# A change to a kernel

A Trainium2 kernel in raw Bass. Each change is traced through the code before it is run; then its result is given, and at the end why.

## The inputs

From the reference program:

~~~python
kernel_name = 'mk_xattn_ffn_d4_seqx_r8_e29c04'
~~~

The reference program's inputs, by name, type and shape:

~~~text
x: float32 [4, 512, 128]
ctx_1024: float32 [4, 77, 128]
mask_1x1xSxS2_fk1: float32 [1, 1, 512, 77]
mask_BxS2_bk1: bool [4, 77]
L0_xattn_Wq: float32 [128, 128]
L0_xattn_bq: float32 [128]
L0_xattn_Wk: float32 [128, 128]
L0_xattn_bk: float32 [128]
L0_xattn_Wv: float32 [128, 128]
L0_xattn_bv: float32 [128]
L0_xattn_Wo: float32 [128, 128]
L0_xattn_bo: float32 [128]
L0_ffn_gate_w: float32 [8, 128]
L0_ffn_w_up: float32 [8, 256, 128]
L0_ffn_w_down: float32 [8, 128, 256]
L0_ffn_expert_bias: float32 [8]
L1_xattn_Wq: float32 [128, 1024]
L1_xattn_Wkv: float32 [128, 2048]
L1_xattn_Wout: float32 [1024, 128]
L1_xattn_bout: float32 [128]
L1_ffn_gate_w: float32 [8, 128]
L1_ffn_gate_b: float32 [8]
L1_ffn_w1: float32 [8, 512, 128]
L1_ffn_b1: float32 [8, 512]
L1_ffn_w2: float32 [8, 128, 512]
L1_ffn_b2: float32 [8, 128]
L2_xattn_Wq: float32 [128, 1024]
L2_xattn_Wkv: float32 [128, 2048]
L2_xattn_Wo: float32 [1024, 128]
L2_xattn_bo: float32 [128]
L2_ffn_w1_w: float32 [512, 128]
L2_ffn_w1_s: float32 [512]
L2_ffn_w2_w: float32 [512, 128]
L2_ffn_w2_s: float32 [512]
L2_ffn_h1_w: float32 [512, 512]
L2_ffn_h1_s: float32 [512]
L2_ffn_h2_w: float32 [512, 512]
L2_ffn_h2_s: float32 [512]
L2_ffn_w3_w: float32 [128, 512]
L2_ffn_w3_s: float32 [128]
L3_xattn_Wq: float32 [128, 512]
L3_xattn_Wk: float32 [128, 512]
L3_xattn_Wv: float32 [128, 512]
L3_xattn_Wo: float32 [512, 128]
L3_xattn_bo: float32 [128]
L3_ffn_centroids: float32 [8, 128]
L3_ffn_w1: float32 [8, 128, 512]
L3_ffn_b1: float32 [8, 512]
L3_ffn_w2: float32 [8, 512, 128]
L3_ffn_b2: float32 [8, 128]
L3_ffn_gamma: float32 [8, 128]
L3_ffn_beta: float32 [8, 128]
~~~

## The kernel

This version passes the check below. Parts that the changes do not touch are left out, as marked.

~~~python
from contextlib import ExitStack
import numpy as np
import concourse.bass as bass
from concourse import mybir
F32 = mybir.dt.float32
F32R = mybir.dt.float32r
I32 = mybir.dt.int32
U32 = mybir.dt.uint32
U8 = mybir.dt.uint8
ALU = mybir.AluOpType
ACT = mybir.ActivationFunctionType
AX = mybir.AxisListType.X
P = 128
NT = 16
KEYS = 77
NB = 4
BK = NB * KEYS
NE = 8
EROWS = 2048 + P
SPARE = NE * EROWS
EPS = 1e-5
class Engine:
    def __init__(self, name, e, sem):
        self.name, self.e, self.sem, self.n, self.seen = name, e, sem, 0, {}
    def wait(self, *tokens):
        for t in tokens:
            if t is not None and self.seen.get(id(t[0]), 0) < t[1]:
                self.seen[id(t[0])] = t[1]
                self.e.wait_ge(*t)
    def do(self, fn, *tokens):
        self.wait(*tokens)
        self.n += 1
        fn(self.e).then_inc(self.sem, 1)
        return self.sem, self.n
    def quiet(self, fn, *tokens):
        self.wait(*tokens)
        fn(self.e)
class Dmas:
    def __init__(self, sems):
        self.sems, self.n = sems, 0
    def start(self, eng, fn, *tokens):
        k, r = self.n % len(self.sems), self.n // len(self.sems)
        self.n += 1
        sem = self.sems[k]
        if r:
            eng.wait((sem, 16 * r))
        eng.wait(*tokens)
        fn(eng.e).then_inc(sem, 16)
        return sem, 16 * (r + 1)
def program(nc, D, O):
    with ExitStack() as ctx:
        body(nc, ctx, D, O)
def body(nc, ctx, D, O):
    def sb(name, shape, dt=F32):
        return ctx.enter_context(nc.sbuf_tensor("s_" + name, shape, dt))
    def sem(name):
        return ctx.enter_context(nc.semaphore(name))
    pe, dve, act, pool, sp = (
        Engine(n, e, sem("done_" + n)) for n, e in (("pe", nc.tensor), ("dve", nc.vector), ("act", nc.scalar),
                                                    ("pool", nc.gpsimd), ("sp", nc.sync)))
    loads = {}
    load_sems = Dmas([sem(f"ld{i}") for i in range(72)])
# ... lines 63 to 68 left out
    bank = [ctx.enter_context(nc.psum_tensor(f"bank{i}", [P, 512], F32))[:, :] for i in range(8)]
    free = [None] * 8
    turn = {}
    def take(name, banks):
        k = turn.get(name, -1) + 1
        turn[name] = k
        return banks[k % len(banks)]
    top = [-(-nc.sbuf_base // 64) * 64]
    def put(name, shape, dt=F32, at=None):
        n = int(np.prod(shape[1:])) * (1 if dt == U8 else 4)
        o = top[0] if at is None else at
        if at is None:
            top[0] += -(-n // 32) * 32
        t = nc.alloc_sbuf_tensor_at("s_" + name, shape, dt, offset=o)
        return t[tuple(slice(None) for _ in shape)]
    x = put("x", [P, NT, P])
    xn = put("xn", [P, NT, P])
    ident = put("ident", [P, P])
    tri = put("tri", [P, P])
    ones = put("ones", [P, P])
    hmask = put("hmask", [P, 16])
    iota8 = put("iota8", [P, 8])
    iotar = put("iotar", [P, 16])
    iotaj = put("iotaj", [P, 39])
    ebase = put("ebase", [P, 8])
    ctxT = put("ctxT", [P, BK])
    b1T = put("b1T", [P, 32])
    b2bc = put("b2bc", [P, NE * P])
    gT = put("gT", [P, 3, 8])
    gb = put("gb", [P, 2, 8])
    bo = put("bo", [P, 4, P])
    bcol = put("bcol", [P, 3])
    s3bc = put("s3bc", [P, P])
    scol = put("scol", [P, 4, 4])
    gamT = put("gamT", [P, 8])
    betT = put("betT", [P, 8])
    mk0 = put("mk0", [P, 4, KEYS])
    mku = put("mku", [P, BK], U8)
    mk2 = put("mk2", [P, NB, KEYS])
    zero = put("zero", [P, P])
    stat = [put(f"stat{i}", [P, 16]) for i in range(9)]
    bsts = [put(f"bst{k}", [P, 4, 6]) for k in range(2)]
    bags = [put(f"bag{k}", [P, 4, 2]) for k in range(2)]
    nvs = [[put(f"nv{k}{i}", [P, 4]) for i in range(6)] for k in range(2)]
    ra = [put(f"ra{i}", [P, 4, 8]) for i in range(8)]
    m8 = put("m8", [P, 4, 8])
    i8 = put("i8", [P, 4, 8], U32)
    ixf = put("ixf", [P, 2, 4])
    OH = put("OH", [P, 2, NT, 8])
    POS = put("POS", [P, NT, 8])
    Sg = put("Sg", [P, 8])
    Eb = put("Eb", [P, 4, 8])
    slf = put("slf", [P, 2, 4])
    sli = put("sli", [P, 2, NT], I32)
    yli = put("yli", [P, 2, NT], I32)
    wgt = put("wgt", [P, 2, NT])
    ysf = put("ysf", [P, 2, NT])
    ytmp = put("ytmp", [P, NT, 8])
    cnt = put("cnt", [P, 8])
    cmp16 = put("cmp16", [P, 8, 16])
    cs = [put(f"cs{i}", [P, 16]) for i in range(4)]
    jt = [put(f"jt{i}", [P, 39, 8]) for i in range(3)]
    jf = [put(f"jf{i}", [P, 39]) for i in range(2)]
    je = put("je", [P, 40], I32)
    jr = put("jr", [P, 40], I32)
    tl = put("tl", [P, 8], I32)
    tlf = put("tlf", [P, 8])
    xb = [put(f"xb{i}", [P, P]) for i in range(2)]
    yg = [put(f"yg{i}", [P, P]) for i in range(8)]
    at_x = top[0]
    xq = put("xq", [P, 4, P])
    xT = [put(f"xT{i}", [P, 4, P]) for i in range(3)]
    moe1 = put("moe1", [P, 4096])
    moe2 = put("moe2", [P, 4096])
    arena = put("arena", [P, 5632])
    wk = put("wk", [P, 1024])
    wv = put("wv", [P, 1024])
    wqT = put("wqT", [P, 8, P])
    wo = put("wo", [P, 8, P])
    at_k = top[0]
    GM = put("GM", [P, 4, 512])
    VW = put("VW", [P, NB, 10, P])
    A = put("A", [P, NB, 16 * KEYS])
    at_s = top[0]
    S = [put(f"S{i}", [P, 16 * KEYS]) for i in range(3)]
    PT = [put(f"PT{i}", [P, 10, P]) for i in range(2)]
    xe = [put(f"xe{i}", [P, P]) for i in range(4)]
    xeT = [put(f"xeT{i}", [P, P]) for i in range(2)]
    yo = [put(f"yo{i}", [P, P]) for i in range(4)]
    Vbd = put("Vbd", [P, 16 * KEYS], at=at_s)
    VWT = put("VWT", [P, NB, 16 * KEYS], at=at_s)
    hs = [put(f"hs{i}", [P, 512], at=at_x + 2048 * i) for i in range(2)]
    hT = [put(f"hT{i}", [P, 512], at=at_x + 4096 + 2048 * i) for i in range(2)]
    at_a = at_s - 4 * NB * 16 * KEYS
    fa, fb = ([put(f"f{n}{i}", [P, 4, 512], at=at_a + 16384 * m + 8192 * i) for i in range(2)]
              for m, n in enumerate("ab"))
    ft = [put(f"ft{i}", [P, 512], at=at_a + 32768 + 2048 * i) for i in range(2)]
    xf = [put(f"xf{i}", [P, 4, P], at=at_k + 2048 * i) for i in range(4)]
    scratch = {}
    for L, nbk in (("L0", 39), ("L1", 23), ("L3", 23)):
        scratch[L] = (nc.dram_tensor(f"xs_{L}", [SPARE + P, P], F32, kind="Internal").ap(),
                      nc.dram_tensor(f"ys_{L}", [nbk * P, P], F32, kind="Internal").ap())
    def load(key, dst, src, *tokens, eng=None):
        loads[key] = load_sems.start(eng or sp, lambda e: e.dma_start(dst, src), *tokens)
    def v_loads(L, inner):
        load(L + "wv", wv[:, 0:inner], D[L + "_wv"], kw_free[0])
        load(L + "wo", wo[:, 0:inner // P, :], D[L + "_wo"], kw_free[0])
    def k_loads(L, inner, *wq_free):
        load(L + "wk", wk[:, 0:inner], D[L + "_wk"], kw_free[1])
        load(L + "wqT", wqT[:, 0:inner // P, :], D[L + "_wqT"], kw_free[1], *wq_free)
    load("ctxT", ctxT[:, :], D["ctxT"])
    load("L0wk", wk[:, 0:P], D["L0_wk"])
    load("bcol", bcol[:, :], D["bcol"])
    load("hmask", hmask[:, :], D["hmask"], eng=act)
    for g in range(4):
        load(f"x{g}", x[:, 4 * g:4 * g + 4, :], D["x"][:, 4 * g:4 * g + 4, :], eng=act if g % 2 else sp)
    load("ident", ident[:, :], D["ident"], eng=act)
    load("L0wv", wv[:, 0:P], D["L0_wv"])
    load("L0wqT", wqT[:, 0:1, :], D["L0_wq"])
    load("L0wo", wo[:, 0:1, :], D["L0_wo"])
    load("mk0", mk0[:, :, :], D["mk0"])
    load("mku", mku[:, :], D["mku"])
    for n, t in (("bo", bo), ("gT", gT), ("gb", gb), ("tri", tri), ("iota8", iota8), ("iotar", iotar),
                 ("iotaj", iotaj), ("ebase", ebase), ("s3bc", s3bc), ("scol", scol), ("gamT", gamT),
                 ("betT", betT)):
        load(n, t[tuple(slice(None) for _ in t.shape)], D[n])
    load("L0w1", arena[:, 0:2048], D["L0_w1"])
    load("L0w2", arena[:, 2048:4096], D["L0_w2"])
    load("L1w1", moe1[:, :], D["L1_w1"])
    load("L1w2", moe2[:, :], D["L1_w2"])
    load("L1b1T", b1T[:, :], D["L1_b1T"])
    load("L1b2", b2bc[:, :], D["L1_b2"])
    t_zero = pool.do(lambda e: e.memset(zero, 0.0))
    t_ones = pool.do(lambda e: e.memset(ones, 1.0))
    for c in cs:
        t_cs = pool.do(lambda e: e.memset(c, 0.0))
    spare_done = {}
    for L in ("L0", "L1", "L3"):
        spare_done[L] = misc_d.start(sp, lambda e: e.dma_start(scratch[L][0][SPARE:SPARE + P, :], zero), t_zero)
    t_sg0 = pool.do(lambda e: e.memset(Sg, 0.0))
    def mm(out, lhsT, rhs, start, stop):
        return lambda e: e.matmul(out, lhsT, rhs, start=start, stop=stop)
    def rep(ap, n, at):
        v = ap.unsqueeze(at)
        shape = list(v.shape)
        shape[at] = n
        return v.broadcast_to(shape)
    def flat(ap):
        return ap.rearrange("p a b -> p (a b)")
    def now(eng):
        return eng.sem, eng.n
    woven = []
    def tick(n=1, hurry=False):
        for _ in range(n):
            kinds = set()
            for entry in list(woven):
                if entry[2] in kinds:
                    continue
                kinds.add(entry[2])
                entry[1] -= 1
                if entry[1] <= 0 or hurry:
                    try:
                        entry[1] = next(entry[0]) or 1
                    except StopIteration:
                        woven.remove(entry)
    def drain(*gens):
        while woven and (not gens or any(e[0] in gens for e in woven)):
            tick(1, True)
    def weave(gen, kind="before"):
        woven.append([gen, 0, kind])
        return gen
    def run(gen, ticks=1):
        for _ in gen:
            tick(ticks)
    x_ready = [loads[f"x{g}"] for g in range(4) for _ in range(4)]
    xn_free = [[] for _ in range(4)]
    ln_last = [None, None]
    def layer_norm(src, dst, g, ready, out, k):
# ... lines 247 to 258 left out
        yield 6
        w = dve.do(lambda e: e.tensor_tensor(nv[3], nv[2], nv[2], ALU.mult), w)
        yield
        w = dve.do(lambda e: e.tensor_tensor(nv[4], nv[3], nv[0], ALU.mult), w)
        yield
        w = dve.do(lambda e: e.tensor_scalar(nv[3], nv[4], -0.5, 1.5, ALU.mult, ALU.add), w)
        yield
        w = dve.do(lambda e: e.tensor_tensor(nv[5], nv[2], nv[3], ALU.mult), w)
        yield
        for t in range(4):
            w2 = dve.do(lambda e: e.tensor_scalar(dst(4 * g + t), src(4 * g + t), bag[:, t, 0:1],
                                                  nv[5][:, t:t + 1], ALU.subtract, ALU.mult), w, *xn_free[g])
            if t % 2:
                yield
        xn_free[g] = []
        ln_last[k] = w2
        out["ln"] = w2
        yield 10
    xT_free = [None, None, None]
    xq_free = [None]
    def transposed(src, g, ready, dst, dst_free, out):
        b = take("T", (4, 5))
        for t in range(4):
            w = pe.do(lambda e: e.transpose(bank[b][:, P * t:P * t + P], src(4 * g + t), ident),
                      ready, loads["ident"], free[b])
        xn_free[g].append(w)
        w = act.do(lambda e: e.activation(flat(dst), bank[b], ACT.Copy), w, *dst_free)
        free[b] = w
        out["T"] = w
        yield 8
    a_free = [()]
    kw_free = [None, None]
    gm_free = [None]
    KB = (0, 1, 2, 3)
    s_free = [None] * 3
    pt_free = [None] * 2
    def vw_out(b, n, ts, done, cols, on_dve=False):
        def copy(dst, src):
            if on_dve:
                return dve.do(lambda e: e.tensor_copy(dst, src), done, *a_free[0])
            return act.do(lambda e: e.activation(dst, src, ACT.Copy), done, *a_free[0])
        full = [t for t in ts if P * t + P <= cols]
        if full:
            w = copy(flat(VW[:, n, full[0]:full[-1] + 1, :]),
                     bank[b][:, P * (full[0] % 4):P * (full[-1] % 4) + P])
        for t in ts:
            if t not in full:
                m = cols - P * t
                w = copy(VW[0:m, n, t, :], bank[b][0:m, P * (t % 4):P * (t % 4) + P])
        free[b] = w
        return w
    def kside0(out):
        b = take("K", KB)
        w = pe.do(mm(bank[b][:, 0:BK], wk[:, 0:P], ctxT, True, True), loads["L0wk"], loads["ctxT"])
        w = dve.do(lambda e: e.tensor_scalar(GM[:, 0, 0:BK], bank[b][:, 0:BK], bcol[:, 1:2], float(8 ** -0.5),
                                             ALU.add, ALU.mult), w, loads["bcol"])
        free[b] = w
        yield
        hm = rep(hmask, KEYS, 2)
        for n in range(NB):
            wa = dve.do(lambda e: e.tensor_tensor(
                A[:, n, :].rearrange("p (h k) -> p h k", k=KEYS),
                rep(GM[:, 0, KEYS * n:KEYS * n + KEYS], 16, 1), hm, ALU.mult), w, loads["hmask"])
            out["A", n] = [wa]
            yield
        b = take("K", KB)
        w = pe.do(mm(bank[b][:, 0:BK], wv[:, 0:P], ctxT, True, True), loads["L0wv"], free[b])
        w = act.do(lambda e: e.activation(GM[:, 1, 0:BK], bank[b][:, 0:BK], ACT.Identity, bias=bcol[:, 2:3]), w)
        free[b] = w
        yield
        used = None
        for n in range(NB):
            w2 = pool.do(lambda e: e.tensor_tensor(
                Vbd.rearrange("p (h k) -> p h k", k=KEYS),
                rep(GM[:, 1, KEYS * n:KEYS * n + KEYS], 16, 1), hm, ALU.mult), w, used, loads["hmask"])
            yield
            for q in range(3):
                b = take("K", KB)
                ts = list(range(4 * q, min(4 * q + 4, 10)))
                for t in ts:
                    m = min(P, 16 * KEYS - P * t)
                    used = pe.do(mm(bank[b][0:m, P * (t % 4):P * (t % 4) + P], Vbd[:, P * t:P * t + m],
                                    wo[:, 0, :], True, True), w2, free[b], loads["L0wo"])
                out["V", n] = [vw_out(b, n, ts, used, 16 * KEYS)]
                yield
        gm_free[0] = kw_free[0] = kw_free[1] = used
        s_free[0] = used
    def kside(L, nh, out, v, gone=()):
        scale = float(64 ** -0.5)
        cols = nh * KEYS
        nt = -(-cols // P)
        slot_free = [gm_free[0]] * 4
        ws = {0: [None, None], 1: [None, None]}
        def products(q):
            left, right, ln, rn = ((wv, wo, "wv", "wo"), (wk, wqT, "wk", "wqT"))[v]
            bs = [take("K", KB), take("K", KB)]
            for p in range(4 * q, 4 * q + 4):
                for r in range(2):
                    w = pe.do(mm(bank[bs[r]][:, P * (p % 4):P * (p % 4) + P],
                                 left[64 * r:64 * r + 64, P * p:P * p + P], right[64 * r:64 * r + 64, p, :],
                                 True, True), loads[L + ln], loads[L + rn], free[bs[r]])
            k = 2 * (q % 2)
            wd = dve.do(lambda e: e.tensor_copy(GM[:, k, :], bank[bs[0]]), w, slot_free[k])
            free[bs[0]] = wd
            w = act.do(lambda e: e.activation(GM[:, k + 1, :], bank[bs[1]], ACT.Copy), w, slot_free[k + 1])
            free[bs[1]] = w
            return wd, w
        def fold(h, done):
            slot = 2 * (h // 8 % 2) + h % 2
            m = P * (h // 2 % 4)
            b = take("K", KB)
            w = pe.do(mm(bank[b][:, 0:BK], GM[:, slot, m:m + P], ctxT, True, True), free[b], done[h % 2])
            slot_free[slot] = w
            d = (VWT, A)[v][:, :, h * KEYS:(h + 1) * KEYS]
            sc = (1.0, scale)[v]
            ready = (gone, a_free[0])[v]
            src = bank[b][:, 0:BK].rearrange("p (n k) -> p n k", k=KEYS)
            if h % 2:
                w = act.do(lambda e: e.activation(d, src, ACT.Copy, scale=sc), w, *ready)
            else:
                w = dve.do(lambda e: e.tensor_scalar(d, src, sc, None, ALU.mult), w, *ready)
            ws[v][h % 2] = w
            free[b] = w
        done = {}
        for q in range(nh // 8 + 1):
            if q < nh // 8:
                done[q] = products(q)
                yield
            if q:
                for h in range(8 * q - 8, 8 * q):
                    fold(h, done[q - 1])
                    yield
        gm_free[0] = kw_free[v] = now(pe)
        if v:
            for n in range(NB):
                out["A", n] = ws[1]
            return
        k = 0
        for n in range(NB):
            for q in range(-(-nt // 4)):
                b = take("K", KB)
                ts = list(range(4 * q, min(4 * q + 4, nt)))
                for t in ts:
                    m = min(P, cols - P * t)
                    w = pe.do(lambda e: e.transpose(bank[b][0:m, P * (t % 4):P * (t % 4) + P],
                                                    VWT[:, n, P * t:P * t + m], ident), *ws[0], free[b])
                out["V", n] = vw_out(b, n, ts, w, cols, k % 2)
                k += 1
                yield
            out["V", n] = now(act), now(dve)
        for i in range(3):
            s_free[i] = w
        for i in range(2):
            pt_free[i] = w
# ... lines 413 to 416 left out
    GROUPS = {"L0": [(0, 6), (6, 12), (12, 16)], "L1": [(0, 6), (6, 10), (10, 16)],
              "L2": [(0, 6), (6, 12), (12, 16)], "L3": [(0, 6), (6, 8)]}
    BY_ROW = {"L0": 6, "L1": 10, "L2": 16, "L3": 6}
    def att_scores(L, nh, T, k, xt_ready, out):
        i = T.i
        s, C, r0 = T.s, nh * KEYS, BY_ROW[L]
        sm, nm = stat[3 + s], stat[s]
        lhs = xT[k][:, i % 4, :]
        T.e = []
        for (h0, h1) in GROUPS[L]:
            b = take("S", (0, 1, 2, 3))
            c0, c1, n = h0 * KEYS, h1 * KEYS, h1 - h0
            w = pe.do(mm(bank[b][:, 0:c1 - c0], lhs, A[:, T.n, c0:c1], True, True), xt_ready, free[b],
                      *out["A", T.n])
            src = bank[b][:, 0:c1 - c0].rearrange("p (h k) -> p h k", k=KEYS)
            dst = S[s][:, c0:c1].rearrange("p (h k) -> p h k", k=KEYS)
            if L == "L2":
                w = dve.do(lambda e: e.scalar_tensor_tensor(dst, src, -5.0, rep(mk2[:, T.n, :], n, 1),
                                                            ALU.max, ALU.min), w, t_mk2, s_free[s])
                free[b] = w
                T.e.append(act.do(lambda e: e.activation(S[s][:, c0:c1], S[s][:, c0:c1], ACT.Exp), w))
                tick()
                yield
                continue
            if L == "L0":
                w = dve.do(lambda e: e.tensor_tensor(dst, src, rep(mk0[:, i % 4, :], n, 1), ALU.add),
                           w, t_mk0, s_free[s])
                free[b] = w
                src = dst
                tick()
            wm = dve.do(lambda e: e.tensor_reduce(nm[:, h0:h1], src, AX, ALU.max, negate=True), w, st_free[s])
            tick()
            if h0 < r0:
                w = dve.do(lambda e: e.tensor_tensor(dst, src, rep(nm[:, h0:h1], KEYS, 2), ALU.add), wm, s_free[s])
                T.e.append(act.do(lambda e: e.activation(S[s][:, c0:c1], S[s][:, c0:c1], ACT.Exp), w))
                tick()
            else:
                for h in range(h0, h1):
                    a = slice(h * KEYS, h * KEYS + KEYS)
                    w = act.do(lambda e: e.activation(S[s][:, a], src[:, h - h0, :], ACT.Exp,
                                                      bias=nm[:, h:h + 1], accum_out=sm[:, h:h + 1]),
                               wm, s_free[s], st_free[s])
                    if h % 2:
                        tick()
                T.e.append(w)
            if L != "L0":
                free[b] = w
            yield
        xT_free[k] = now(pe)
    def att_norm(L, nh, T):
        s, C, r0 = T.s, nh * KEYS, BY_ROW[L]
        v = S[s][:, 0:C].rearrange("p (h k) -> p h k", k=KEYS)
        w = dve.do(lambda e: e.tensor_reduce(stat[3 + s][:, 0:r0], v[:, 0:r0, :], AX, ALU.add), *T.e, st_free[s])
        tick()
        w = dve.do(lambda e: e.reciprocal(stat[6 + s][:, 0:nh], stat[3 + s][:, 0:nh]), w)
        w = pool.do(lambda e: e.tensor_tensor(v, v, rep(stat[6 + s][:, 0:nh], KEYS, 2), ALU.mult), w)
        st_free[s] = w
        T.p = w
        tick()
    def att_transpose(L, nh, T):
        i, s, C = T.i, T.s, nh * KEYS
        nt = -(-C // P)
        k = i % 2
        T.xb = pool.do(lambda e: e.tensor_tensor(xb[k], x[:, i, :], bo[:, int(L[1]), :], ALU.add), x_ready[i],
                       loads["bo"], xb_free[k])
        T.pt = []
        for q in range(-(-nt // 4)):
            b = take("T", (4, 5))
            ts = list(range(4 * q, min(4 * q + 4, nt)))
            for t in ts:
                m = min(P, C - P * t)
                w = pe.do(lambda e: e.transpose(bank[b][0:m, P * (t % 4):P * (t % 4) + P],
                                                S[s][:, P * t:P * t + m], ident), T.p, free[b])
            full = [t for t in ts if P * t + P <= C]
            if full:
                dst = flat(PT[k][:, full[0]:full[-1] + 1, :])
                src = bank[b][:, P * (full[0] % 4):P * (full[-1] % 4) + P]
                wc = act.do(lambda e: e.activation(dst, src, ACT.Copy), w, pt_free[k])
            for t in ts:
                if t not in full:
                    m = C - P * t
                    wc = act.do(lambda e: e.activation(PT[k][0:m, t, :],
# ... lines 499 to 501 left out
            free[b] = wc
            s_free[s] = w
            tick()
            yield
    def att_out(L, nh, T, out):
        i, C = T.i, nh * KEYS
        nt = -(-C // P)
        k = i % 2
        b = 6
        for t in range(nt):
            m = min(P, C - P * t)
            w = pe.do(mm(bank[b][:, 0:P], PT[k][0:m, t, :], VW[0:m, T.n, t, :], t == 0, t == nt - 1),
                      free[b], T.pt[t // 4], *out["V", T.n])
            if t % 4 == 3:
                tick()
        pt_free[k] = w
        T.pv = w
    def att_add(T):
        i, k, b = T.i, T.i % 2, 6
        w = dve.do(lambda e: e.tensor_tensor(x[:, i, :], bank[b][:, 0:P], xb[k], ALU.add), T.pv, T.xb)
        free[b] = w
        xb_free[k] = w
        x_ready[i] = w
        tick()
    route = {"last": None, "eb": None, "sg": t_sg0, "sent": [], "oh": None, "w": None}
    def routing(L, layer, topk, g, out):
        R = route
# ... lines 529 to 587 left out
        free[b] = wpos
# ... lines 589 to 614 left out
    def schedule(L, topk, nbk, out):
        R = route
# ... lines 617 to 619 left out
        free[b] = w
# ... lines 621 to 642 left out
        w2 = dve.do(lambda e: e.tensor_tensor(c, rep(ij, 8, 2), rep(cum, nbk, 1), ALU.is_lt), w)
# ... lines 644 to 667 left out
        for k in range(topk):
            w7 = dve.do(lambda e: e.tensor_tensor(ytmp, POS, OH[:, k, :, :], ALU.mult), w7)
            yield
            w7 = dve.do(lambda e: e.tensor_reduce(ysf[:, k, :], ytmp, AX, ALU.add), w7)
# ... lines 672 to 678 left out
    def experts(L, nbk, w1, w2, hid, out, needed):
        R = route
        nh = hid // P
        xs, ys = scratch[L]
        ET = mybir.EngineType
        eng_type = {"pe": ET.PE, "dve": ET.DVE, "act": ET.Activation}
        rows, T, EV = {}, {}, {}
        stored = out["stored"] = []
        gone = [now(e) for e in (pe, dve, act, pool)]
        sp.wait(out["row"], *R["sent"], *out["tails"], spare_done[L], *gone)
        for e in (dve, act):
            e.wait(*gone)
        R["sent"] = []
        def load_block(j):
            k = blk["n"] % 4
            blk["n"] += 1
            v = nc.values_load(jr[0:1, j:j + 1], engines=[ET.SP], min_val=0, max_val=SPARE,
                               skip_runtime_bounds_check_because="by construction")
            rows[j] = k, blk_in.start(sp, lambda e: e.dma_start(xe[k], xs[bass.ds(v, P), :]), bfree["xe"][k])
        def expert_of(eng, j):
            eng.wait(out["expert"])
            EV[eng.name, j] = nc.values_load(je[0:1, j:j + 1], engines=[eng_type[eng.name]], min_val=0,
                                             max_val=NE - 1, skip_runtime_bounds_check_because="by construction")
        def stage1(j):
            k, w = rows[j]
            b = take("BX", (6, 7))
            w = pe.do(lambda e: e.transpose(bank[b][:, 0:P], xe[k], ident), w, free[b])
            bfree["xe"][k] = w
            q = j % 2
            if L == "L3":
                expert_of(dve, j)
                v = EV["dve", j]
                w = dve.do(lambda e: e.tensor_scalar(xeT[q], bank[b][:, 0:P], gamT[:, bass.ds(v, 1)],
                                                     betT[:, bass.ds(v, 1)], ALU.mult, ALU.add),
                           w, bfree["xeT"][q], *needed)
            else:
# ... lines 715 to 717 left out
        def stage2(j):
            q = j % 2
            expert_of(pe, j)
            b = take("BH", (0, 1))
            w = pe.do(lambda e: e.matmul(bank[b][:, 0:hid], xeT[q], w1[:, bass.ds(EV["pe", j] * hid, hid)],
                                         start=True, stop=True), T[j], free[b], *needed)
            bfree["xeT"][q] = w
            if L == "L0":
                w = act.do(lambda e: e.activation(hs[q][:, 0:hid], bank[b][:, 0:hid], ACT.Relu), w, bfree["hs"][q])
            else:
# ... lines 728 to 730 left out
        def stage3(j):
            q = j % 2
            b = take("BT", (2, 3))
            for t in range(nh):
                w = pe.do(lambda e: e.transpose(bank[b][:, P * t:P * t + P], hs[q][:, P * t:P * t + P], ident),
                          T[j], free[b])
            bfree["hs"][q] = w
            if L == "L0":
                w = act.do(lambda e: e.activation(hT[q][:, 0:hid], bank[b][:, 0:hid], ACT.Square), w,
                           bfree["hT"][q])
            else:
                expert_of(act, j)
                wr = w
                for t in range(nh):
                    w = act.do(lambda e: e.activation(
                        hT[q][:, P * t:P * t + P], bank[b][:, P * t:P * t + P], ACT.Relu,
                        bias=b1T[:, bass.ds(EV["act", j] * 4 + t, 1)]), wr, bfree["hT"][q], *needed)
            free[b] = w
            T[j] = w
        def stage4(j):
            q = j % 2
            b = take("BY", (4, 5))
            for t in range(nh):
                w = pe.do(lambda e: e.matmul(bank[b][:, 0:P], hT[q][:, P * t:P * t + P],
                                             w2[:, bass.ds(EV["pe", j] * hid + P * t, P)],
                                             start=(t == 0), stop=(t == nh - 1)), T[j], free[b])
            bfree["hT"][q] = w
            k = j % 4
            if L == "L0":
                w = dve.do(lambda e: e.tensor_copy(yo[k], bank[b][:, 0:P]), w, bfree["yo"][k])
            else:
                if ("dve", j) not in EV:
                    expert_of(dve, j)
                w = dve.do(lambda e: e.tensor_tensor(yo[k], bank[b][:, 0:P], b2bc[:, bass.ds(EV["dve", j] * P, P)],
# ... lines 765 to 787 left out
    def collect(L, g, topk, out, extra=None):
        ys = scratch[L][1]
        got = []
        for t in range(4):
            for c in range(topk):
                k = yg_n[0] % 8
                yg_n[0] += 1
                got.append((4 * g + t, c, k, gath.start(pool, lambda e: e.indirect_dma_start(
                    yg[k], None, ys, bass.IndirectOffsetOnAxis(ap=yli[:, c, 4 * g + t:4 * g + t + 1], axis=0)),
                    out["place"], *out["stored"], yg_free[k])))
                yield 2
        yield 3
        for i, c, k, wg in got:
            if L == "L1":
                w = dve.do(lambda e: e.tensor_tensor(x[:, i, :], x[:, i, :], yg[k], ALU.add), wg, x_ready[i])
            else:
                w = dve.do(lambda e: e.scalar_tensor_tensor(x[:, i, :], yg[k], wgt[:, c, i:i + 1], x[:, i, :],
                                                            ALU.mult, ALU.add), wg, extra, x_ready[i])
            yg_free[k] = w
            x_ready[i] = w
            yield
        route["w"] = w
    xt = lambda i: x[:, i, :]
    xnt = lambda i: xn[:, i, :]
    t_mk0 = dve.do(lambda e: e.tensor_scalar(mk0, mk0, -1e9, None, ALU.mult), loads["mk0"])
    w = dve.do(lambda e: e.tensor_copy(flat(mk2), mku), loads["mku"])
    t_mk2 = dve.do(lambda e: e.tensor_scalar(mk2, mk2, 10.0, -5.0, ALU.mult, ALU.add), w)
    def before(L, g, out, first=None):
        if first:
            yield from first(g)
        yield from layer_norm(xt, xnt, g, x_ready[4 * g:4 * g + 4], out, 0)
        if L != "L0":
            yield from transposed(xnt, g, out["ln"], xT[g % 2], [xT_free[g % 2]], out)
            return
        yield from transposed(xnt, g, out["ln"], xq, [xq_free[0]], out)
        b = take("T", (4, 5))
        w = pe.do(mm(bank[b], wqT[:, 0, :], flat(xq), True, True), out["T"], loads["L0wqT"], free[b])
        xq_free[0] = w
        w = act.do(lambda e: e.activation(flat(xT[g % 2]), bank[b], ACT.Identity, bias=bcol[:, 0:1]),
                   w, loads["bcol"], xT_free[g % 2])
        free[b] = w
        out["T"] = w
        yield 2
    def after_route(L, layer, topk):
        def go(g):
            out = {}
            yield from layer_norm(xt, xnt, g, x_ready[4 * g:4 * g + 4], out, 1)
            yield from transposed(xnt, g, out["ln"], xT[2], [xT_free[2]], out)
            if L == "L3":
                w = out["ln"]
                for t in range(4):
                    i = 4 * g + t
                    x_ready[i] = pool.do(lambda e: e.tensor_tensor(x[:, i, :], x[:, i, :], xn[:, i, :], ALU.add),
                                         w, x_ready[i])
                    yield
                xn_free[g].append(x_ready[4 * g + 3])
                yield from layer_norm(xnt, xnt, g, [w], out, 1)
            yield from routing(L, layer, topk, g, out)
        return go
    def attention(L, nh, kv, first, after, group0):
        Ts = {}
        made = {0: group0}
        gens = {}
        for s in range(NT + 4):
            if s % 4 == 0 and s // 4 + 1 < 4:
                g = s // 4 + 1
                made[g] = {}
                gens[g] = weave(before(L, g, made[g], first))
            if s < NT and s // 4 in gens:
                drain(gens[s // 4])
            if s < NT:
                T = Ts[s] = Tile()
                T.i, T.n, T.s = s, s // 4, s % 3
                scores = att_scores(L, nh, T, T.n % 2, made[T.n]["T"], kv)
            else:
                scores = iter(())
            turned = att_transpose(L, nh, Ts[s - 2]) if 0 <= s - 2 < NT else iter(())
            next(scores, None)
            if 0 <= s - 1 < NT:
                att_norm(L, nh, Ts[s - 1])
            if 0 <= s - 4:
                att_add(Ts[s - 4])
                if (s - 4) % 4 == 3:
                    weave(after((s - 4) // 4), "after")
            next(turned, None)
            next(scores, None)
            next(turned, None)
            next(scores, None)
            if 0 <= s - 3 < NT:
                att_out(L, nh, Ts[s - 3], kv)
            for _ in turned:
                pass
            for _ in scores:
                pass
        a_free[0] = [now(pe)]
    nc.scalar.preload_act_table_set("natural_log_exp_and_others")
    kv, g0 = {}, {}
    weave(before("L0", 0, g0))
    run(kside0(kv))
    drain()
    v_loads("L1", 1024)
    attention("L0", 16, kv, None, after_route("L0", 0, 2), g0)
    k_loads("L1", 1024, xq_free[0])
    sched = {}
    weave(schedule("L0", 2, 39, sched), "after")
    kv = {}
    run(kside("L1", 16, kv, 1), 2)
    k_loads("L2", 1024)
    drain()
    experts("L0", 39, arena[:, 0:2048], arena[:, 2048:4096], 256, sched, [loads["L0w1"], loads["L0w2"]])
    experts_done = now(pe)
    wsq = dve.do(lambda e: e.tensor_tensor(wgt, wgt, wgt, ALU.mult), sched["place"])
    def first1(g):
        return collect("L0", g, 2, sched, wsq)
    def from_experts(L, first, kv):
        g0 = {}
        weave(before(L, 0, g0, first))
        run(kside(L, 16, kv, 0, [now(e) for e in (pe, dve, act, pool)]), 2)
        drain()
        return g0
    g0 = from_experts("L1", first1, kv)
    v_loads("L2", 1024)
    o = 0
    for n, c in (("w1", 512), ("w2", 512), ("h1", 2048), ("h2", 2048), ("w3", 512)):
        load("L2" + n, arena[:, o:o + c], D["L2_" + n], experts_done, x_ready[3])
        o += c
    attention("L1", 16, kv, first1, after_route("L1", 1, 1), g0)
    sched1 = {}
    weave(schedule("L1", 1, 23, sched1), "after")
    kv = {}
    run(kside("L2", 16, kv, 1), 2)
    k_loads("L3", 512)
    drain()
    experts("L1", 23, moe1, moe2, 512, sched1, [loads[n] for n in ("L1w1", "L1w2", "L1b1T", "L1b2")])
    last = [now(pe), now(act), now(dve)]
    def first2(g):
        return collect("L1", g, 1, sched1)
    g0 = from_experts("L2", first2, kv)
    v_loads("L3", 512)
    last.append(x_ready[3])
    for n, t in (("w1", moe1), ("w2", moe2)):
        for c in range(0, 4096, 1024):
            load(f"L3{n}{c}", t[:, c:c + 1024], D["L3_" + n][:, c:c + 1024], *last)
    load("L3b1T", b1T, D["L3_b1T"], *last)
    load("L3b2", b2bc, D["L3_b2"], *last)
    fx = [{} for _ in range(4)]
    def for_ffn(g):
        yield from layer_norm(xt, xnt, g, x_ready[4 * g:4 * g + 4], fx[g], 1)
        yield from transposed(xnt, g, fx[g]["ln"], xf[g], [gm_free[0]], fx[g])
    attention("L2", 16, kv, first2, for_ffn, g0)
    drain()
    def ffn():
        gone = [now(e) for e in (pe, act, dve, pool)]
        O1, O2, O3, O4, O5 = 0, 512, 1024, 3072, 5120
        FB = (0, 1, 2, 3)
# ... lines 943 to 945 left out
        def up(g, ws):
            q2 = g % 2
            for o in range(4):
                b = take("F", FB)
                w = pe.do(mm(bank[b], arena[:, O1 + P * o:O1 + P * o + P], flat(xf[g]), True, True),
                          fx[g]["T"], free[b], loads["L2w1"])
                q = o % 2
                w = act.do(lambda e: e.activation(ft[q], bank[b], ACT.Silu, scale=scol[:, 0, o:o + 1]),
                           w, loads["scol"], ft_free[q])
                free[b] = w
                b = take("F", FB)
                w2 = pe.do(mm(bank[b], arena[:, O2 + P * o:O2 + P * o + P], flat(xf[g]), True, True), free[b],
                           loads["L2w2"])
                w = dve.do(lambda e: e.scalar_tensor_tensor(fa[q2][:, o, :], bank[b], scol[:, 1, o:o + 1], ft[q],
                                                            ALU.mult, ALU.mult), w, w2)
                free[b] = w
                ft_free[q] = w
                ws[o] = w
        def mid(src, dst, off, sc, wn, g, ws):
            q2 = g % 2
            new = {}
            for o in range(4):
                b = take("F", FB)
                for kk in range(4):
                    w = pe.do(mm(bank[b], arena[:, off + 512 * kk + P * o:off + 512 * kk + P * o + P],
                                 src[q2][:, kk, :], kk == 0, kk == 3), free[b], ws[kk], loads[wn])
                w = act.do(lambda e: e.activation(dst[q2][:, o, :], bank[b], ACT.Gelu, scale=scol[:, sc, o:o + 1]),
# ... lines 973 to 976 left out
        def down(g, ws):
            for t in range(4):
                i = 4 * g + t
                b = take("FY", (6, 7))
                for kk in range(4):
                    w = pe.do(mm(bank[b][:, 0:P], fa[g % 2][:, kk, P * t:P * t + P],
                                 arena[:, O5 + P * kk:O5 + P * kk + P], kk == 0, kk == 3),
                              free[b], ws[kk], loads["L2w3"])
                q = t % 2
                w = dve.do(lambda e: e.tensor_tensor(xb[q], bank[b][:, 0:P], s3bc, ALU.mult), w,
                           loads["s3bc"], xb_free[q])
                free[b] = w
                w = pool.do(lambda e: e.tensor_tensor(x[:, i, :], x[:, i, :], xb[q], ALU.add), w, x_ready[i])
                xb_free[q] = w
                x_ready[i] = w
# ... lines 992 to 1003 left out
    l3 = [loads[n] for n in ("L3b1T", "L3b2", *(f"L3w{i}{c}" for i in (1, 2) for c in range(0, 4096, 1024)))]
    kv, g0 = {}, {}
    weave(before("L3", 0, g0))
    run(kside("L3", 8, kv, 1), 2)
    run(kside("L3", 8, kv, 0, [now(e) for e in (pe, dve, act, pool)]), 2)
    drain()
    nc.scalar.preload_act_table_set("natural_log_exp_and_others")
    attention("L3", 8, kv, None, after_route("L3", 2, 1), g0)
    sched3 = {}
    weave(schedule("L3", 1, 23, sched3), "after")
    drain()
    experts("L3", 23, moe1, moe2, 512, sched3, [*l3, loads["gamT"], loads["betT"]])
    w = act.do(lambda e: e.activation(ysf[:, 0, :], wgt[:, 0, :], ACT.Exp, scale=-1.0), sched3["place"])
    w = dve.do(lambda e: e.tensor_scalar_add(ysf[:, 1, :], ysf[:, 0, :], 1.0), w)
    wal = dve.do(lambda e: e.reciprocal(wgt[:, 0, :], ysf[:, 1, :]), w)
    for g in range(4):
        run(collect("L3", g, 1, sched3, wal))
        outs.start(sp, lambda e: e.dma_start(O["out"][:, 4 * g:4 * g + 4, :], x[:, 4 * g:4 * g + 4, :]),
                   *x_ready[4 * g:4 * g + 4])
# ... lines 1023 to 1027 left out
def kernel(**inputs):
# ... lines 1029 to 1032 left out
    I = {k: _np.asarray(v) for k, v in inputs.items()}
    def cols(w):
        k, n = w.shape
        return w.reshape(k // 128, 128, n).transpose(1, 0, 2)
    def flat(w):
        return w.reshape(w.shape[0], -1)
    def wide(v):
        return _np.broadcast_to(v.reshape(1, -1), (128, v.size))
    f4 = _np.float32
    A = {}
    A["x"] = I["x"].reshape(16, 128, 128).transpose(1, 0, 2)
    A["ctxT"] = I["ctx_1024"].reshape(308, 128).T
    A["mk0"] = I["mask_1x1xSxS2_fk1"].reshape(4, 128, 77).transpose(1, 0, 2)
    A["mku"] = wide(I["mask_BxS2_bk1"])
    p = _np.arange(128)
    A["ident"] = _np.eye(128, dtype=f4)
    A["tri"] = (p[:, None] < p[None, :]).astype(f4)
    A["hmask"] = (p[:, None] // 8 == _np.arange(16)[None, :]).astype(f4)
    A["iota8"] = wide(_np.arange(8, dtype=f4))
    A["iotar"] = wide(128 * _np.arange(16, dtype=f4))
# ... lines 1053 to 1057 left out
    for L, o in (("L1", "Wout"), ("L2", "Wo")):
# ... lines 1059 to 1084 left out
    arrays, D = {}, {}
    for name, a in A.items():
        a = _np.ascontiguousarray(a)
        arrays["in_" + name] = a
        D[name] = nc.dram_tensor("in_" + name, a.shape, _mybir.dt.from_np(a.dtype), kind="ExternalInput").ap()
    out = nc.dram_tensor("out_0", (128, 16, 128), _mybir.dt.float32, kind="ExternalOutput").ap()
# ... lines 1091 to 1095 left out
~~~

## The check

Each version is built for the chip and then run in the instruction-level simulator with its race detector on. The run must end, and the outputs must be finite and agree with the reference within bounds. A version can fail by a data race, a semaphore race, a deadlock, NaN or inf, wrong values, a read of memory that it has not written, or a refusal by the build. The simulator fills memory that was never written with NaN and refuses most reads of bytes that still belong to an earlier tile.

## Change 1, to the kernel above

~~~diff
--- before.py
+++ after.py
@@ -138,6 +138,7 @@
     at_x = top[0]
     xq = put("xq", [P, 4, P])
     xT = [put(f"xT{i}", [P, 4, P]) for i in range(3)]
+    at_m = top[0]
     moe1 = put("moe1", [P, 4096])
     moe2 = put("moe2", [P, 4096])
     arena = put("arena", [P, 5632])
@@ -155,7 +156,7 @@
     xe = [put(f"xe{i}", [P, P]) for i in range(4)]
     xeT = [put(f"xeT{i}", [P, P]) for i in range(2)]
     yo = [put(f"yo{i}", [P, P]) for i in range(4)]
-    Vbd = put("Vbd", [P, 16 * KEYS], at=at_s)
+    Vbd = [put(f"Vbd{i}", [P, 16 * KEYS], at=at_m + 64 * KEYS * i) for i in range(2)]
     VWT = put("VWT", [P, NB, 16 * KEYS], at=at_s)
     hs = [put(f"hs{i}", [P, 512], at=at_x + 2048 * i) for i in range(2)]
     hT = [put(f"hT{i}", [P, 512], at=at_x + 4096 + 2048 * i) for i in range(2)]
@@ -194,8 +195,6 @@
         load(n, t[tuple(slice(None) for _ in t.shape)], D[n])
     load("L0w1", arena[:, 0:2048], D["L0_w1"])
     load("L0w2", arena[:, 2048:4096], D["L0_w2"])
-    load("L1w1", moe1[:, :], D["L1_w1"])
-    load("L1w2", moe2[:, :], D["L1_w2"])
     load("L1b1T", b1T[:, :], D["L1_b1T"])
     load("L1b2", b2bc[:, :], D["L1_b2"])
     t_zero = pool.do(lambda e: e.memset(zero, 0.0))
@@ -307,42 +306,44 @@
                 w = copy(VW[0:m, n, t, :], bank[b][0:m, P * (t % 4):P * (t % 4) + P])
         free[b] = w
         return w
-    def kside0(out):
+    def kside0(out, then):
+        hm = rep(hmask, KEYS, 2)
         b = take("K", KB)
         w = pe.do(mm(bank[b][:, 0:BK], wk[:, 0:P], ctxT, True, True), loads["L0wk"], loads["ctxT"])
-        w = dve.do(lambda e: e.tensor_scalar(GM[:, 0, 0:BK], bank[b][:, 0:BK], bcol[:, 1:2], float(8 ** -0.5),
-                                             ALU.add, ALU.mult), w, loads["bcol"])
-        free[b] = w
-        yield
-        hm = rep(hmask, KEYS, 2)
+        wk_ = dve.do(lambda e: e.tensor_scalar(GM[:, 0, 0:BK], bank[b][:, 0:BK], bcol[:, 1:2], float(8 ** -0.5),
+                                               ALU.add, ALU.mult), w, loads["bcol"])
+        free[b] = wk_
+        b = take("K", KB)
+        w = pe.do(mm(bank[b][:, 0:BK], wv[:, 0:P], ctxT, True, True), loads["L0wv"], free[b])
+        wv_ = act.do(lambda e: e.activation(GM[:, 1, 0:BK], bank[b][:, 0:BK], ACT.Identity, bias=bcol[:, 2:3]),
+                     w, loads["bcol"])
+        free[b] = wv_
+        yield
+        used = [None, None]
+        out["n"] = 0
+        b = 7
         for n in range(NB):
             wa = dve.do(lambda e: e.tensor_tensor(
                 A[:, n, :].rearrange("p (h k) -> p h k", k=KEYS),
-                rep(GM[:, 0, KEYS * n:KEYS * n + KEYS], 16, 1), hm, ALU.mult), w, loads["hmask"])
+                rep(GM[:, 0, KEYS * n:KEYS * n + KEYS], 16, 1), hm, ALU.mult), wk_, loads["hmask"])
             out["A", n] = [wa]
             yield
-        b = take("K", KB)
-        w = pe.do(mm(bank[b][:, 0:BK], wv[:, 0:P], ctxT, True, True), loads["L0wv"], free[b])
-        w = act.do(lambda e: e.activation(GM[:, 1, 0:BK], bank[b][:, 0:BK], ACT.Identity, bias=bcol[:, 2:3]), w)
-        free[b] = w
-        yield
-        used = None
-        for n in range(NB):
-            w2 = pool.do(lambda e: e.tensor_tensor(
-                Vbd.rearrange("p (h k) -> p h k", k=KEYS),
-                rep(GM[:, 1, KEYS * n:KEYS * n + KEYS], 16, 1), hm, ALU.mult), w, used, loads["hmask"])
-            yield
+            wb = pool.do(lambda e: e.tensor_tensor(
+                Vbd[n % 2].rearrange("p (h k) -> p h k", k=KEYS),
+                rep(GM[:, 1, KEYS * n:KEYS * n + KEYS], 16, 1), hm, ALU.mult), wv_, used[n % 2], loads["hmask"])
+            yield 8
             for q in range(3):
-                b = take("K", KB)
                 ts = list(range(4 * q, min(4 * q + 4, 10)))
                 for t in ts:
                     m = min(P, 16 * KEYS - P * t)
-                    used = pe.do(mm(bank[b][0:m, P * (t % 4):P * (t % 4) + P], Vbd[:, P * t:P * t + m],
-                                    wo[:, 0, :], True, True), w2, free[b], loads["L0wo"])
-                out["V", n] = [vw_out(b, n, ts, used, 16 * KEYS)]
-                yield
-        gm_free[0] = kw_free[0] = kw_free[1] = used
-        s_free[0] = used
+                    w = pe.do(mm(bank[b][0:m, P * (t % 4):P * (t % 4) + P], Vbd[n % 2][:, P * t:P * t + m],
+                                 wo[:, 0, :], True, True), wb, free[b], loads["L0wo"])
+                out["V", n] = [vw_out(b, n, ts, w, 16 * KEYS)]
+                yield 4
+            used[n % 2] = w
+            out["n"] = n + 1
+        gm_free[0] = kw_free[0] = kw_free[1] = w
+        then()
     def kside(L, nh, out, v, gone=()):
         scale = float(64 ** -0.5)
         cols = nh * KEYS
@@ -826,7 +827,7 @@
         w = act.do(lambda e: e.activation(flat(xT[g % 2]), bank[b], ACT.Identity, bias=bcol[:, 0:1]),
                    w, loads["bcol"], xT_free[g % 2])
         free[b] = w
-        out["T"] = w
+        out["T"] = out["q"] = w
         yield 2
     def after_route(L, layer, topk):
         def go(g):
@@ -855,6 +856,8 @@
                 gens[g] = weave(before(L, g, made[g], first))
             if s < NT and s // 4 in gens:
                 drain(gens[s // 4])
+            while s < NT and ("A", s // 4) not in kv:
+                tick(1, True)
             if s < NT:
                 T = Ts[s] = Tile()
                 T.i, T.n, T.s = s, s // 4, s % 3
@@ -873,6 +876,8 @@
             next(scores, None)
             next(turned, None)
             next(scores, None)
+            while 0 <= s - 3 < NT and (("V", (s - 3) // 4) not in kv or (L == "L0" and kv["n"] <= (s - 3) // 4)):
+                tick(1, True)
             if 0 <= s - 3 < NT:
                 att_out(L, nh, Ts[s - 3], kv)
             for _ in turned:
@@ -883,9 +888,13 @@
     nc.scalar.preload_act_table_set("natural_log_exp_and_others")
     kv, g0 = {}, {}
     weave(before("L0", 0, g0))
-    run(kside0(kv))
-    drain()
-    v_loads("L1", 1024)
+    def more_loads():
+        v_loads("L1", 1024)
+        load("L1w1", moe1, D["L1_w1"], kw_free[0])
+        load("L1w2", moe2, D["L1_w2"], kw_free[0])
+    weave(kside0(kv, more_loads), "key")
+    while ("A", 0) not in kv or "q" not in g0:
+        tick(1, True)
     attention("L0", 16, kv, None, after_route("L0", 0, 2), g0)
     k_loads("L1", 1024, xq_free[0])
     sched = {}
~~~

### Trace

1. The diff, hunk by hunk.
- `at_m = top[0]` names the start of `moe1`.
- `Vbd` becomes two buffers at `at_m + 64 * KEYS * i`; before it shared S[0]'s bytes.
- The two early loads of `moe1` and `moe2` go.
- `kside0` computes both projections first, then per n does A, Vbd and VW, with bank 7 in place of KB banks. It sets `out["n"]`, drops `s_free[0] = used` and ends with `then()`.
- `before` also sets `out["q"]`.
- `attention` gains two `while ... tick(1, True)` loops.
- The driver weaves `kside0` as kind "key", and `more_loads` issues wv, wo, moe1 and moe2 loads.

2. Space. `Vbd` is [128, 1232] fp32, 4928 bytes per partition, and 64 * 77 = 4928. Vbd0 covers at_m+0..4927 and Vbd1 covers at_m+4928..9855. `moe1` is 16384 bytes, so both fit inside it. Both starts are multiples of 4, and `top` does not grow.

3. Who else touches `moe1` during L0? The only early writer was the L1w1 load. It now waits for `kw_free[0]`, set to `w` one line before `then()`. That `w` is the last VW matmul, n=3, t=9. The Trainium skill's TensorE page states that matmuls start and complete in program order, so this token covers every read of both Vbd buffers. Each of those matmuls waited for its pool write `wb`. The load therefore follows all writes and reads. `moe2` has no earlier user in the printed lines.

4. Vbd rotation by hand. n=0 writes Vbd0 with `used[0]` None; n=1 writes Vbd1 with None; n=2 writes Vbd0 after `used[0]`, the t=9 matmul of n=0; n=3 writes Vbd1 after the t=9 matmul of n=1. `used[n % 2] = w` comes after the q loop, and `w` at that point is the matmul token, because `vw_out` keeps its own local `w`. Write after read is held by a wait.

5. Projections. The first takes bank 0 and DVE writes GM[:, 0]; the second takes bank 1 and ACT writes GM[:, 1]. The A op waits on `wk_`, the Vbd op on `wv_`, both on hmask. ACT now waits on `loads["bcol"]` itself, which matters because `bcol[:, 2:3]` is its bias. `free[0]` and `free[1]` hold the evacuations, and the first score matmuls in banks 0 and 1 wait on `free[b]`.

6. Bank 7 within `kside0`. For q=0, four matmuls into columns 0..511 wait `free[7]`, then `vw_out` copies them on ACT and sets `free[7]`. q=1 repeats. For q=2, t=8 is full and t=9 has m = 1232 - 1152 = 80; two ACT copies follow and the last token is stored. Every matmul is its own start/stop group, so clearing the bank's bits harms nothing: the PSUM page says bits are cleared, not data. No yield falls between the matmuls and the `free` update.

7. Can another user hold bank 7 across a yield while `kside0` runs? Score banks are 0..3, transposes 4 and 5, att_out 6. Routing's bank choice is left out. Its first weave is at s=7, after `att_add` of tile 3. How far is `kside0` then? It needs 1 + 4*5 = 21 resumptions to yield, plus one to end. The start loop hurries both kinds until "q" is in g0. The printed part of `before` alone gives about 9 or more resumptions (the yield 6, four between arithmetic ops, two in the t loop, the yield 10, the yield 8), and each tick resumes "key" once too. About 12 remain, worth at most around 50 ordinary ticks. L0 scores tick 3+5+4 = 12 times per tile; tiles 0..3 give 48, and norm (2 each), transpose (3 each) and out add more than 10. s=4..6 give over 36 more. `kside0` has ended well before s=7, so routing cannot meet it in bank 7, whatever bank it uses.

8. Do attention reads get complete data? Scores for s read `A[:, s // 4]`; the loop before them hurries until `("A", s // 4)` exists, and the matmul waits `*out["A", T.n]`. For att_out, `("V", n)` appears already after q=0, which would be partial. The added test `kv["n"] <= (s - 3) // 4` closes that: at s=3 it requires n >= 1, at s=7 n >= 2, at s=15 n >= 4. `out["n"] = n + 1` comes only after q=2, so `out["V", n]` then holds the t=9 copy. ACT is a strict FIFO and its copies increment one counter, so that value covers the earlier copies.

9. Can the loops spin for ever? "A" and "n" are produced by the woven "key" generator, and `tick(1, True)` resumes it each time. For L1, L2 and L3, `kside` with v=1 sets all "A" and with v=0 all "V" before attention; the `L == "L0"` test short-circuits before `kv["n"]` is read, so there is no KeyError.

10. Does a removed wait matter? `s_free[0] = used` protected S[0] from Vbd. Vbd is no longer there, so S[0]'s first writer has nothing to wait for. VWT still lies at `at_s`, but its first write is in L1 with `gone` covering all four engines.

11. The removed `drain()`. Group 0's `before` is left suspended at its last yield, with all instructions issued. `out["T"]` and `out["q"]` are set together, so made[0]["T"] is the final xT token, not the xq one; the test on "q" exists for exactly this. Group 1's `before` shares kind "before" and sits later in the list, so it starts after the remnant ends. It writes xT[1] while tiles 0..3 read xT[0].

12. Weights. `v_loads("L1")` overwrites wv and wo after the last VW matmul; their L0 readers are all earlier PE matmuls. `k_loads("L1")` runs after attention, with `kw_free[1]` set (n=4 is forced by s=15) and `xq_free[0]` covering wqT reads in `before`. GM slot 1 is rewritten by ACT in L1 after `gm_free[0]`, a PE token that waited on the last pool read. Slot 0 was read by DVE for A, and DVE itself rewrites it after L0 attention consumed those A results.

13. Semaphores and queues. Loads total about 59 of 72 semaphores, so none is reused and the new order changes only the index. Each wait names a token already emitted in trace order, including SP's wait for PE, so no cycle can form. Operands stay legal: pool reads and writes SBUF only, and ACT and DVE evacuate PSUM in fp32.

14. Left out in part, among others: routing, layer_norm, att_transpose, schedule, experts. Nothing printed ties them to Vbd or to moe1 in L0.

15. Weighing. No fault was followed to an end. The riskiest new access is att_out reading VW while `kside0` still fills later n; the line `kv["n"] <= (s - 3) // 4` closes it. Next is the L1w1 load over Vbd, closed by `kw_free[0]`. The remaining doubt lies in unseen bank 7 use, which the tick count keeps apart. The forecast is a pass.

Verdict before the run: it passes the check (chance of passing: 89 in 100).

### Result

The version passed the check.

## Why change 1 passed

A near version read memory that it had not written, or went out of bounds:

~~~text
RuntimeError: Attempt to read data for sbuf tensor s_xT0_146 (id: 103) accessed memory that's uninitialized
~~~

From that version to this one:

~~~diff
--- before.py
+++ after.py
@@ -828,5 +828,5 @@
                    w, loads["bcol"], xT_free[g % 2])
         free[b] = w
-        out["T"] = w
+        out["T"] = out["q"] = w
         yield 2
     def after_route(L, layer, topk):
@@ -894,5 +894,5 @@
         load("L1w2", moe2, D["L1_w2"], kw_free[0])
     weave(kside0(kv, more_loads), "key")
-    while ("A", 0) not in kv or "T" not in g0:
+    while ("A", 0) not in kv or "q" not in g0:
         tick(1, True)
     attention("L0", 16, kv, None, after_route("L0", 0, 2), g0)
~~~

The place most easily broken is the start of attention. The old `drain()` is gone, and `attention` never drains group 0, since `gens` holds only groups 1 to 3. In `before`, `transposed(xnt, g, out["ln"], xq, ...)` first stores `out["T"]`, the token of the ACT copy into xq. Only after its `yield 8` does `before` issue the projection matmul and the ACT write of `xT[g % 2]`. `out["T"] = out["q"] = w` marks that later point, and `"q" not in g0` holds the loop until it is reached.

The near version tested `"T" not in g0`, false too early. Tile 0's score matmul could then be issued with `lhs = xT[0]`, its wait on `xt_ready` covering only the xq copy, while the projection was not yet in the program. The message names `s_xT0_146` as uninitialized, which fits; it does not name the reading instruction, but the score matmul is the only reader of xT[0] in the printed L0 code.

The deciding rule comes from the code: a token looked up by key does not cover a write issued after the one it was taken from, and the key "T" is set twice. The message confirms the effect. On a chip the near version would likely use stale bytes; not run.

The trace in hindsight. Step 11 decided it: it saw that "T" is first the xq token and that "q" exists to reach the xT one, which is what the near version's run shows. Step 15 nonetheless ranked the `kv["n"]` guard on VW as the riskiest access. Recounted and agreeing: 21 yields in `kside0`, 12 ticks per tile of L0 scores, 59 loads on 72 semaphores. Step 7 left routing's bank unseen and relied on a tick estimate with `layer_norm` partly left out; the pass settles that doubt for the simulator's check only.

To carry over. When a full drain is replaced by a test for a key in a generator's output dictionary, check every place that sets the key; if an earlier stage sets it for another buffer, the consumer can be issued before its producer.
